# A change to a kernel

A Trainium2 kernel in Tile for eight cores. Each change is traced through the code before it is run; then its result is given, and at the end why.

## The reference

~~~python
import numpy as np
import jax
import jax.numpy as jnp
def _softmax(x, axis=-1):
    return jax.nn.softmax(x, axis=axis)
def _gelu(x):
    return jax.nn.gelu(x, approximate=True)
def _silu(x):
    return jax.nn.silu(x)
def _sigmoid(x):
    return jax.nn.sigmoid(x)
def _layernorm(x, axis=-1, eps=1e-05):
    m = jnp.mean(x, axis=axis, keepdims=True)
    v = jnp.var(x, axis=axis, keepdims=True)
    return (x - m) / jnp.sqrt(v + eps)
def _scatter_add(tgt, idx, src, axis=0):
    return tgt.at[idx].add(src)
def _segment_sum(src, seg, n):
    return jax.ops.segment_sum(src, seg, n)
kernel_name = 'mk_xattn_ffn_d1_seqx_r8_4abb95'
def setup_float32(seed: int=0):
    np.random.seed(seed)
    _w = jnp.asarray
    def _rec_inputs():
        import jax
        import jax.numpy as jnp
        _rk = jax.random.key(0)
        x = 0.0003765 + 1 * jax.random.normal(jax.random.fold_in(_rk, 1), (8, 128, 256), jnp.float32)
        _lenS = 128 - jax.random.randint(jax.random.fold_in(_rk, 7), (8,), 0, max(1, 128 // 4) + 1, jnp.int32)
        _lenS2 = 128 - jax.random.randint(jax.random.fold_in(_rk, 8), (8,), 0, max(1, 128 // 4) + 1, jnp.int32)
        _ctx_2048P = jax.random.normal(jax.random.fold_in(_rk, 11), (8, 16, 256), jnp.float32)
        _ctx_2048c = jax.random.dirichlet(jax.random.fold_in(_rk, 511), 0.3 * jnp.ones((16,), jnp.float32), (8, 128))
        _ctx_2048t = jnp.einsum('bsk,bkd->bsd', _ctx_2048c, _ctx_2048P)
        _ctx_2048t = _ctx_2048t * jax.lax.rsqrt(jnp.mean(jnp.square(_ctx_2048t)) + 1e-12) * 0.953939
        ctx_2048 = -0.000292821 + 1.00034 * (_ctx_2048t + 0.3 * jax.random.normal(jax.random.fold_in(_rk, 611), (8, 128, 256), jnp.float32))
        return (x, ctx_2048)
    x, ctx_2048 = _rec_inputs()
    def _L0_xattn_setup():
        import jax, jax.numpy as jnp
        import numpy as np
        key = jax.random.key(0)
        k1, k2, k3, k4, k5 = jax.random.split(key, 5)
        B, D_MODEL, L = (2, 128, 256)
        HEAD_DIM = 8
        H = D_MODEL // HEAD_DIM
        return {'k': jax.random.normal(k1, (B, D_MODEL, L), dtype=jnp.float32), 'v': jax.random.normal(k2, (B, D_MODEL, L), dtype=jnp.float32), 'q': jax.random.normal(k3, (B, D_MODEL, L), dtype=jnp.float32), 'ssm_kernel': jax.random.normal(k4, (H, L), dtype=jnp.float32), 'D': jax.random.normal(k5, (H,), dtype=jnp.float32), 'head_dim': HEAD_DIM}
    _L0_xattn_all = _L0_xattn_setup()
    _L0_xattn_in = {k: v for k, v in _L0_xattn_all.items() if k in ('ssm_kernel', 'D')}
    del _L0_xattn_all
    def _L0_ffn_setup():
        import jax, jax.numpy as jnp
        import numpy as np
        H, F, E, K = (256, 128, 16, 4)
        ROUTED_SCALE = 1.0
        key = jax.random.key(0)
        ks = jax.random.split(key, 9)
        s = 0.02
        return {'x': jax.random.normal(ks[0], (4, 64, H), jnp.float32), 'router_w': jax.random.normal(ks[1], (E, H), jnp.float32) * s, 'router_bias': jnp.zeros((E,), jnp.float32), 'expert_gate_w': jax.random.normal(ks[2], (E, F, H), jnp.float32) * s, 'expert_up_w': jax.random.normal(ks[3], (E, F, H), jnp.float32) * s, 'expert_down_w': jax.random.normal(ks[4], (E, H, F), jnp.float32) * s, 'shared_gate_w': jax.random.normal(ks[5], (F, H), jnp.float32) * s, 'shared_up_w': jax.random.normal(ks[6], (F, H), jnp.float32) * s, 'shared_down_w': jax.random.normal(ks[7], (H, F), jnp.float32) * s}
    _L0_ffn_all = _L0_ffn_setup()
    _L0_ffn_in = {k: v for k, v in _L0_ffn_all.items() if k in ('router_w', 'router_bias', 'expert_gate_w', 'expert_up_w', 'expert_down_w', 'shared_gate_w', 'shared_up_w', 'shared_down_w')}
    del _L0_ffn_all
    return {'x': x, 'ctx_2048': ctx_2048, 'L0_xattn_ssm_kernel': _L0_xattn_in['ssm_kernel'], 'L0_xattn_D': _L0_xattn_in['D'], 'L0_ffn_router_w': _L0_ffn_in['router_w'], 'L0_ffn_router_bias': _L0_ffn_in['router_bias'], 'L0_ffn_expert_gate_w': _L0_ffn_in['expert_gate_w'], 'L0_ffn_expert_up_w': _L0_ffn_in['expert_up_w'], 'L0_ffn_expert_down_w': _L0_ffn_in['expert_down_w'], 'L0_ffn_shared_gate_w': _L0_ffn_in['shared_gate_w'], 'L0_ffn_shared_up_w': _L0_ffn_in['shared_up_w'], 'L0_ffn_shared_down_w': _L0_ffn_in['shared_down_w']}
def reference_float32(x, ctx_2048, L0_xattn_ssm_kernel, L0_xattn_D, L0_ffn_router_w, L0_ffn_router_bias, L0_ffn_expert_gate_w, L0_ffn_expert_up_w, L0_ffn_expert_down_w, L0_ffn_shared_gate_w, L0_ffn_shared_up_w, L0_ffn_shared_down_w):
    import jax
    import jax.numpy as jnp
    def _L0_xattn_ref(k, v, q, ssm_kernel, D, head_dim):
        import jax, jax.numpy as jnp
        import numpy as np
        B, HD, L = k.shape
        H = HD // head_dim
        fft_size = 2 * L
        k_ = k.reshape(B, H, head_dim, L)
        v_ = v.reshape(B, H, head_dim, L)
        q_ = q.reshape(B, H, head_dim, L)
        kv = jnp.einsum('bhil,bhjl->bijhl', k_, v_)
        kv_f = jnp.fft.rfft(kv, n=fft_size)
        kernel_f = jnp.fft.rfft(ssm_kernel, n=fft_size)
        y = jnp.fft.irfft(kv_f * kernel_f, n=fft_size)[..., :L]
        out = y + kv * D[None, None, None, :, None]
        out = jnp.einsum('bijhl,bhil->bjhl', out, q_)
        out = jnp.transpose(out, (0, 2, 1, 3)).reshape(B, H * head_dim, L)
        return out.astype(k.dtype)
    def _L0_ffn_ref(x, router_w, router_bias, expert_gate_w, expert_up_w, expert_down_w, shared_gate_w, shared_up_w, shared_down_w):
        import jax, jax.numpy as jnp
        import numpy as np
        H, F, E, K = (256, 128, 16, 4)
        ROUTED_SCALE = 1.0
        orig_shape = x.shape
        h = x.reshape(-1, orig_shape[-1])
        T = h.shape[0]
        logits = h @ router_w.T
        scores = jax.nn.sigmoid(logits)
        choice = scores + router_bias[None, :]
        _, topk_idx = jax.lax.top_k(choice, K)
        topk_w = jnp.take_along_axis(scores, topk_idx, axis=1)
        topk_w = topk_w / (topk_w.sum(-1, keepdims=True) + 1e-20)
        topk_w = topk_w * ROUTED_SCALE
        comb = jnp.zeros((T, E), h.dtype).at[jnp.arange(T)[:, None], topk_idx].set(topk_w)
        g = jnp.einsum('th,efh->tef', h, expert_gate_w)
        u = jnp.einsum('th,efh->tef', h, expert_up_w)
        a = jax.nn.silu(g) * u
        routed = jnp.einsum('tef,te,ehf->th', a, comb, expert_down_w)
        shared = jax.nn.silu(h @ shared_gate_w.T) * (h @ shared_up_w.T) @ shared_down_w.T
        return (routed + shared).reshape(orig_shape)
    x = x + _L0_xattn_ref(ctx_2048, ctx_2048, _layernorm(x, axis=-1), L0_xattn_ssm_kernel, L0_xattn_D, 8)
    x = x + _L0_ffn_ref(_layernorm(x, axis=-1), L0_ffn_router_w, L0_ffn_router_bias, L0_ffn_expert_gate_w, L0_ffn_expert_up_w, L0_ffn_expert_down_w, L0_ffn_shared_gate_w, L0_ffn_shared_up_w, L0_ffn_shared_down_w)
    return x
_drawn_inputs = setup_float32
def setup_float32(seed=0):
    import zlib
    import numpy as np
    out = dict(_drawn_inputs(seed))
    spreads = {'L0_ffn_router_bias': (0.0, 0.8)}
    factors = {'L0_ffn_router_w': 8.0,
     'L0_ffn_expert_gate_w': 8.0,
     'L0_ffn_expert_up_w': 8.0,
     'L0_ffn_expert_down_w': 8.0,
     'L0_ffn_shared_gate_w': 8.0,
     'L0_ffn_shared_up_w': 8.0,
     'L0_ffn_shared_down_w': 8.0}
    for name, (base, spread) in spreads.items():
        noise = np.random.default_rng([zlib.crc32(name.encode()), seed]).standard_normal(out[name].shape)
        drawn = base * np.exp(spread * noise) if base else spread * noise
        out[name] = jnp.asarray(drawn.astype(out[name].dtype))
    for name, factor in factors.items():
        out[name] = (out[name] * factor).astype(out[name].dtype)
    return out
def setup_inputs():
    return {k: jnp.asarray(v).astype(jnp.bfloat16) for k, v in setup_float32(0).items()}
def reference(**inputs):
    out = reference_float32(**{k: v.astype(jnp.float32) for k, v in inputs.items()})
    return jax.tree.map(lambda v: v.astype(jnp.bfloat16), out)
~~~

## The kernel

This version passes the check below.

~~~python
import concourse.bass as bass
from concourse import mybir
from concourse.libnrt import PhysicalAddress, get_dma_mask_from_physical, logical_to_physical_core_id
BF = mybir.dt.bfloat16
F32 = mybir.dt.float32
ALU = mybir.AluOpType
ACTF = mybir.ActivationFunctionType
ET = mybir.EngineType
G = [list(range(8))]
MESH = ("core_a", "core_b", "hbm")
def input_shard_spec():
    return {
        "x": (None, MESH, None),
        "ctx_2048": (None, MESH, None),
        "L0_xattn_ssm_kernel": (MESH, None),
        "L0_xattn_D": (MESH,),
        "L0_ffn_expert_gate_w": (MESH, None, None),
        "L0_ffn_expert_up_w": (MESH, None, None),
        "L0_ffn_expert_down_w": (MESH, None, None),
        "L0_ffn_shared_gate_w": (MESH, None),
        "L0_ffn_shared_up_w": (MESH, None),
        "L0_ffn_shared_down_w": (MESH, None),
    }
def kernel(tc, ins, outs):
    nc = tc.nc
    with tc.sbuf_pool(name="sb", bufs=1) as sb, tc.tile_pool(
        name="dram", bufs=1, space=bass.MemoryType.DRAM
    ) as dp, tc.psum_pool(name="ps", bufs=1) as ps, tc.manual_schedule(
        engines={ET.PE, ET.Activation, ET.DVE, ET.Pool, ET.SP}
    ):
        body(tc, nc, ins, outs, sb, dp, ps)
def body(tc, nc, ins, outs, sb, dp, ps):
    out = outs[0]
    x, ctx = ins["x"], ins["ctx_2048"]
    ker, Dw = ins["L0_xattn_ssm_kernel"], ins["L0_xattn_D"]
    rw, rb = ins["L0_ffn_router_w"], ins["L0_ffn_router_bias"]
    gw, uw, dw = (ins["L0_ffn_expert_%s_w" % n] for n in ("gate", "up", "down"))
    sgw, suw, sdw = (ins["L0_ffn_shared_%s_w" % n] for n in ("gate", "up", "down"))
    mm = nc.tensor.matmul
    def T(shape, name, dt=BF, **kw):
        return sb.tile(shape, dt, name=name, **kw)
    def big(shape, dt, name):
        return ps.tile(shape, dt, name=name, tag="big", bufs=6)
    c_sb = T([128, 256], "c_sb")
    x_sb = T([128, 256], "x_sb")
    nc.sync.dma_start(out=c_sb[:], in_=ctx[:, :, :].rearrange("b c l -> (b c) l"))
    nc.sync.dma_start(out=x_sb[:], in_=x[:, :, :].rearrange("b c l -> (b c) l"))
    kap = ker[:, :]
    scr = dp.tile([2, 256], BF, name="scr")
    sap = scr[:]
    wg = T([128, 2, 256], "wg")
    wu = T([128, 2, 256], "wu")
    wd = T([128, 2, 256], "wd")
    TT = [T([128, 256], "TT%d" % h) for h in range(2)]
    nc.gpsimd.dma_start(out=scr[:], in_=bass.AP(kap.tensor, kap.offset, [[0, 2], [1, 256]]))
    nc.sync.dma_start(out=TT[1][:], in_=bass.AP(kap.tensor, kap.offset + 129, [[1, 128], [1, 256]]))
    nc.sync.dma_start(out=wg[:], in_=gw[:, :, :].rearrange("e f h -> f e h"))
    nc.sync.dma_start(out=wu[:], in_=uw[:, :, :].rearrange("e f h -> f e h"))
    nc.sync.dma_start(out=TT[0][:], in_=bass.AP(sap.tensor, sap.offset + 129, [[1, 128], [1, 256]]))
    nc.sync.dma_start(out=wd[:], in_=dw[:, :, :].rearrange("e (p c) f -> p e (c f)", c=2))
    sn = T([32, 640], "sn")
    nc.sync.dma_start(out=sn[0:16, 0:256], in_=sgw[:, :])
    nc.sync.dma_start(out=sn[0:16, 256:512], in_=suw[:, :])
    nc.sync.dma_start(out=sn[0:32, 512:640], in_=sdw[:, :])
    idf = T([128, 128], "idf")
    ridf = T([128, 128], "ridf")
    eps = T([128, 1], "eps", F32)
    neg1 = T([128, 128], "neg1")
    nc.vector.memset(neg1[:], -1.0)
    nc.vector.memset(idf[:], 0.0)
    nc.vector.memset(eps[:], 1e-5)
    nc.vector.memset(ridf[:], 0.0)
    nidf = T([128, 128], "nidf")
    nc.vector.memset(nidf[:], 0.0)
    junk = T([128, 1], "junk", F32)
    nc.scalar.activation(junk[:], eps[:], ACTF.Sqrt)
    D_sb = T([128, 2], "D_sb")
    nc.gpsimd.dma_start(out=D_sb[:], in_=Dw[:].partition_broadcast(128))
    nc.gpsimd.affine_select(out=idf[:], in_=idf[:], compare_op=ALU.not_equal, fill=1.0, base=0, pattern=[[-1, 128]], channel_multiplier=1)
    nc.gpsimd.affine_select(out=ridf[:], in_=ridf[:], compare_op=ALU.not_equal, fill=1.0, base=-127, pattern=[[1, 128]], channel_multiplier=1)
    nc.gpsimd.affine_select(out=nidf[:], in_=nidf[:], compare_op=ALU.not_equal, fill=-1.0, base=0, pattern=[[-1, 128]], channel_multiplier=1)
    eid = T([128, 16], "eid", mybir.dt.int32)
    nc.gpsimd.iota(eid[:], pattern=[[1, 16]], base=0, channel_multiplier=0)
    rw_sb = T([16, 256], "rw_sb")
    nc.gpsimd.dma_start(out=rw_sb[:], in_=rw[:, :])
    rb_sb = T([128, 16], "rb_sb")
    nc.gpsimd.dma_start(out=rb_sb[:], in_=rb[:].partition_broadcast(128))
    perm = T([128, 128], "perm")
    nc.vector.tensor_copy(perm[:].rearrange("p (c b) -> p c b", c=16), idf[:].rearrange("p (b c) -> p c b", b=8))
    dmy = [ps.tile([128, 512], F32, name="dmy", tag="sm", bufs=1)]
    def warm(n, w=128):
        for _ in range(n):
            mm(dmy[0][:, 0:w], lhsT=neg1[:, 0:128], rhs=neg1[:, 0:w], start=True, stop=True)
    cr = T([128, 256], "cr")
    ca = c_sb[:]
    nc.vector.tensor_copy(cr[:].rearrange("p (h s) -> p h s", h=2), bass.AP(ca.tensor, ca.offset + 127, [list(ca.ap[0]), [128, 2], [-1, 128]]))
    st1 = T([128, 1, 6], "st1", F32)
    mv1 = T([128, 2], "mv1", F32)
    rs1 = T([128, 1], "rs1", F32)
    nc.vector.bn_stats(st1[:, 0, :], x_sb[:])
    nc.vector.bn_aggr(mv1[:], st1[:])
    warm(17)
    cT_ps = big([128, 2, 128], F32, "cT_ps")
    for h in range(2):
        mm(cT_ps[:, h, :], lhsT=cr[:, h * 128:(h + 1) * 128], rhs=perm[:], start=True, stop=True)
    cT = T([128, 2, 2, 8, 8], "cT")
    nc.scalar.copy(cT[:].rearrange("p h x i b -> p h (x i b)"), cT_ps[:])
    nc.scalar.activation(rs1[:], mv1[:, 1:2], ACTF.Sqrt, bias=eps[:, 0:1])
    def maskT(hh):
        nc.gpsimd.affine_select(out=TT[hh][:, 0:128], in_=TT[hh][:, 0:128], compare_op=ALU.is_ge, fill=0.0, base=-127, pattern=[[1, 128]], channel_multiplier=1)
    dI = T([128, 128], "dI")
    kv = [[T([128, 8, 8, 8], "kv%d%d" % (h, hh)) for hh in range(2)] for h in range(2)]
    def mkkv(h, hh):
        nc.vector.tensor_tensor(
            out=kv[h][hh][:], in0=cT[:, h, hh].unsqueeze(2).to_broadcast([128, 8, 8, 8]),
            in1=cT[:, h, hh].unsqueeze(1).to_broadcast([128, 8, 8, 8]), op=ALU.mult)
    maskT(1)
    wgu = [T([128, 512], "wgu%d" % p) for p in range(2)]
    wdn = [T([128, 256 + 96 * p], "wdn%d" % p) for p in range(2)]
    def wT_g(e, tp):
        for k in range(2):
            nc.tensor.transpose(tp[:, k * 128:(k + 1) * 128], wg[:, e, k * 128:(k + 1) * 128], idf[:])
    def wT_u(e, tp):
        for k in range(2):
            nc.tensor.transpose(tp[:, 256 + k * 128:384 + k * 128], wu[:, e, k * 128:(k + 1) * 128], idf[:])
    def ev_gu(e, tp):
        nc.scalar.copy(wgu[e][:], tp[:, 0:512])
    def wT_d(e, tp):
        for k in range(2):
            nc.tensor.transpose(tp[:, e * 256 + k * 128:e * 256 + 128 + k * 128], wd[:, e, k * 128:(k + 1) * 128], idf[:])
    def ev_d(e, tp):
        nc.scalar.copy(wdn[e][:, 0:256].rearrange("f (p c) -> f c p", c=2), tp[:, e * 256:e * 256 + 256].rearrange("f (c p) -> f c p", c=2))
    yb = [[T([128, 512], "yb%d%d" % (h, hh)) for hh in range(2)] for h in range(2)]
    P = [T([128, 8, 2, 8, 8], "P%d" % h) for h in range(2)]
    qT = T([128, 2, 2, 8, 8], "qT")
    ys = {}
    def conv(h, hh):
        y = ys[h, hh] = big([128, 512], F32, "y%d%d" % (h, hh))
        r = [kv[hf][hh][:].rearrange("p i j b -> p (i j b)") for hf in range(2)]
        if h == 0:
            mm(y[:], lhsT=TT[hh][:, 0:128], rhs=r[0], start=True, stop=True)
        else:
            mm(y[:], lhsT=TT[hh][:, 128:256], rhs=r[0], start=True, stop=False)
            mm(y[:], lhsT=TT[hh][:, 0:128], rhs=r[1], start=False, stop=True)
    def evac(h, hh):
        nc.scalar.copy(yb[h][hh][:], ys[h, hh][:])
    def prod(h, hh, psum=False):
        src = (ys if psum else {(h, hh): yb[h][hh]})[h, hh][:].rearrange("p (i j b) -> p i j b", i=8, j=8)
        nc.vector.tensor_tensor(
            out=P[h][:, :, hh], in0=src, in1=qT[:, h, hh].unsqueeze(2).to_broadcast([128, 8, 8, 8]), op=ALU.mult)
    Wgu = [T([128, 8, 512], "Wgu%d" % p) for p in range(2)]
    Wd = [T([128, 8, 256 + 96 * p], "Wd%d" % p) for p in range(2)]
    every = T([128, 8, 256], "every")
    nc.vector.memset(every[:, 1:8, :], 0.0)
    x1 = [ps.tile([128, 128], F32, name="x1_%d" % h, tag=t, bufs=1) for h, t in enumerate(("acc", "sm"))]
    def x1mm(h):
        mm(x1[h][:], lhsT=perm[:], rhs=x_sb[:, h * 128:(h + 1) * 128], start=True, stop=False)
        for i in range(8):
            mm(x1[h][:], lhsT=P[h][:, i].rearrange("p x j b -> p (x j b)"), rhs=idf[:], start=False, stop=(i == 7))
    outs_ = [Wgu[0], Wgu[1], Wd[0], Wd[1], every]
    with tc.collective(replica_groups=G, shared_outs=[o[:] for o in outs_], sems=5) as cc:
        sems = cc.sems
        def ag(i, src):
            n = cc.remote_dma_broadcast_einops(outs_[i][:], src[:], remote_sem=sems[i], repeat="R p f -> S p R f")
            cc.wait_inc(sems[i], n, acquire=[outs_[i][:]])
        mkkv(0, 1)
        warm(6)
        wpA = big([128, 512], BF, "wpA")
        wT_g(0, wpA)
        warm(2)
        wT_u(0, wpA)
        nc.gpsimd.tensor_tensor(out=dI[:], in0=ridf[:], in1=D_sb[:, 0:1].to_broadcast([128, 128]), op=ALU.mult)
        maskT(0)
        nc.gpsimd.tensor_tensor(out=TT[0][:, 0:128], in0=TT[0][:, 0:128], in1=dI[:], op=ALU.add)
        nc.vector.reciprocal(rs1[:], rs1[:])
        nb1 = T([128, 1], "nb1", F32)
        nc.vector.tensor_scalar(out=nb1[:], in0=mv1[:, 0:1], scalar1=rs1[:, 0:1], scalar2=-1.0, op0=ALU.mult, op1=ALU.mult)
        q_sb = T([128, 256], "q_sb")
        nc.scalar.activation(q_sb[:], x_sb[:], ACTF.Identity, bias=nb1[:, 0:1], scale=rs1[:, 0:1])
        ev_gu(0, wpA)
        nc.vector.scalar_tensor_tensor(out=TT[1][:, 0:128], in0=ridf[:], scalar=D_sb[:, 1:2], in1=TT[1][:, 0:128], op0=ALU.mult, op1=ALU.add)
        mkkv(1, 1)
        ag(0, wgu[0])
        conv(0, 1)
        mkkv(0, 0)
        mkkv(1, 0)
        evac(0, 1)
        qT_ps = big([128, 2, 128], F32, "qT_ps")
        for h in range(2):
            mm(qT_ps[:, h, :], lhsT=q_sb[:, h * 128:(h + 1) * 128], rhs=perm[:], start=True, stop=True)
        nc.vector.tensor_copy(qT[:].rearrange("p h x i b -> p h (x i b)"), qT_ps[:])
        wpB = big([128, 512], BF, "wpB")
        wT_g(1, wpB)
        wT_u(1, wpB)
        conv(1, 1)
        evac(1, 1)
        conv(0, 0)
        conv(1, 0)
        evac(1, 0)
        prod(0, 1)
        prod(0, 0, psum=True)
        prod(1, 1)
        prod(1, 0)
        ev_gu(1, wpB)
        wpD = big([128, 512], BF, "wpD")
        wT_d(0, wpD)
        wT_d(1, wpD)
        wpS = big([128, 128], BF, "wpS")
        for k in range(4):
            nc.tensor.transpose(wpS[:, k * 16:16 + k * 16], sn[0:16, k * 128:(k + 1) * 128], idf[0:16, 0:16])
        nc.tensor.transpose(wpS[:, 64:96], sn[0:32, 512:640], idf[0:32, 0:32])
        for k in range(2):
            nc.tensor.transpose(wpS[:, 96 + k * 16:112 + k * 16], rw_sb[0:16, k * 128:(k + 1) * 128], idf[0:16, 0:16])
        rwT = T([128, 2, 16], "rwT")
        nc.vector.tensor_copy(rwT[:].rearrange("p k e -> p (k e)"), wpS[:, 96:128])
        ag(1, wgu[1])
        x1mm(0)
        st2 = T([128, 2, 6], "st2", F32)
        mv2 = T([128, 2], "mv2", F32)
        rs2 = T([128, 1], "rs2", F32)
        rsb = T([128, 1], "rsb")
        x1b = T([128, 256], "x1b")
        nc.vector.bn_stats(st2[:, 0, :], x1[0][:])
        nc.scalar.copy(x1b[:, 0:128], x1[0][:])
        ev_d(0, wpD)
        ag(2, wdn[0])
        x1mm(1)
        nc.vector.bn_stats(st2[:, 1, :], x1[1][:])
        nc.vector.bn_aggr(mv2[:], st2[:])
        nc.scalar.copy(x1b[:, 128:256], x1[1][:])
        nc.scalar.activation(rs2[:], mv2[:, 1:2], ACTF.Sqrt, bias=eps[:, 0:1])
        nc.scalar.activation(junk[:], eps[:], ACTF.Silu)
        with nc.allow_low_precision(reason="matmul operand"):
            nc.vector.reciprocal(rsb[:], rs2[:])
        hc = big([128, 2, 128], F32, "hc")
        mhi = mv2[:, 0:1].bitcast(BF)[:, 1:2]
        for k in range(2):
            mm(hc[:, k, :], lhsT=x1b[:, k * 128:(k + 1) * 128], rhs=idf[:], start=True, stop=False)
            mm(hc[:, k, :], lhsT=mhi.to_broadcast([128, 128]), rhs=nidf[:], start=False, stop=True)
        rbc = big([128, 128], F32, "rbc")
        mm(rbc[:], lhsT=rsb[:, 0:1].to_broadcast([128, 128]), rhs=idf[:], start=True, stop=True)
        hT = T([128, 2, 128], "hT")
        hcs = T([128, 2, 128], "hcs", F32)
        nc.vector.tensor_copy(hcs[:], hc[:])
        nc.vector.tensor_tensor(out=hT[:], in0=hcs[:], in1=rbc[:].unsqueeze(1).to_broadcast([128, 2, 128]), op=ALU.mult)
        ev_d(1, wpD)
        nc.scalar.copy(wdn[1][:, 256:352], wpS[:, 0:96])
        ag(3, wdn[1])
        rbt = T([128, 16], "rbt", F32)
        nc.vector.scalar_tensor_tensor(out=rbt[:], in0=eid[:], scalar=-(2.0 ** -22), in1=rb_sb[:], op0=ALU.mult, op1=ALU.add)
        lg = ps.tile([128, 16], F32, name="lg", tag="sm", bufs=1)
        for k in range(2):
            mm(lg[:], lhsT=hT[:, k, :], rhs=rwT[:, k, :], start=(k == 0), stop=(k == 1))
        th = T([128, 16], "th", F32)
        sc = T([128, 16], "sc", F32)
        ch = T([128, 16], "ch", F32)
        m8 = T([128, 8], "m8", F32)
        wsel = T([128, 16], "wsel", F32)
        den = T([128, 1], "den", F32)
        comb = T([128, 16], "comb")
        nc.scalar.activation(th[:], lg[:], ACTF.Tanh, scale=0.5)
        nc.vector.tensor_scalar(out=sc[:], in0=th[:], scalar1=0.5, scalar2=0.5, op0=ALU.mult, op1=ALU.add)
        nc.vector.tensor_tensor(out=ch[:], in0=sc[:], in1=rbt[:], op=ALU.add)
        nc.vector.max(m8[:], ch[:])
        nc.vector.scalar_tensor_tensor(out=wsel[:], in0=ch[:], scalar=m8[:, 3:4], in1=sc[:], op0=ALU.is_ge, op1=ALU.mult, accum_out=den[:])
        nc.vector.tensor_scalar(out=den[:], in0=den[:], scalar1=1e-20, scalar2=None, op0=ALU.add)
        nc.vector.reciprocal(den[:], den[:])
        nc.vector.tensor_scalar(out=comb[:], in0=wsel[:], scalar1=den[:, 0:1], scalar2=None, op0=ALU.mult)
        acc = ps.tile([128, 256], F32, name="acco", tag="acc", bufs=1)
        f = "p a b -> p (a b)"
        def wcol(e, o, k):
            r, p = divmod(e, 2)
            return Wgu[p][:, r, o + k * 128:o + (k + 1) * 128]
        def gu(es, nm):
            n = len(es)
            if n == 4:
                g = big([128, n, 128], F32, "g" + nm)[:]
                u = big([128, n, 128], F32, "u" + nm)[:]
            else:
                t = big([128, 2 * n, 128], F32, "gu" + nm)
                g, u = t[:, 0:n, :], t[:, n:2 * n, :]
            for t, o in ((g, 0), (u, 256)):
                for j, e in enumerate(es):
                    for k in range(2):
                        mm(t[:, j, :], lhsT=wcol(e, o, k), rhs=hT[:, k, :], start=(k == 0), stop=(k == 1))
            return g, u
        def cbm(es, nm):
            cb = big([128, 4, 128], F32, "cb" + nm)
            for j, e in enumerate(es):
                mm(cb[:, j, :], lhsT=comb[:, e:e + 1].to_broadcast([128, 128]), rhs=idf[:], start=True, stop=True)
            return cb
        def cbev(cb, nm):
            t = T([128, 4, 128], "cbs" + nm)
            nc.scalar.copy(t[:].rearrange(f), cb[:].rearrange(f))
            return t
        def silu(g, nm):
            t = T([128, g.shape[1], 128], "sg" + nm)
            nc.scalar.activation(t[:], g, ACTF.Silu)
            return t
        def mul(a_, b_, nm):
            t = T([128, a_.shape[1], 128], nm)
            nc.vector.tensor_tensor(out=t[:], in0=a_, in1=b_, op=ALU.mult)
            return t
        def down(es, a, first=False, last=False):
            for j, e in enumerate(es):
                r, p = divmod(e, 2)
                mm(acc[:], lhsT=a[:, j, :], rhs=Wd[p][:, r, 0:256], start=first and j == 0, stop=last and j == len(es) - 1)
        E = [[0, 2, 4, 6], [8, 10, 12, 14], [1, 3, 5, 7], [9, 11, 13, 15]]
        g0, u0 = gu(E[0], "0")
        sg0 = silu(g0, "0")
        g1, u1 = gu(E[1], "1")
        sg1 = silu(g1, "1")
        cb0 = cbm(E[0], "0")
        cs0 = cbev(cb0, "0")
        t0 = mul(sg0[:], u0, "t0")
        cb1 = cbm(E[1], "1")
        cs1 = cbev(cb1, "1")
        a0 = mul(t0[:], cs0[:], "a0")
        t1 = mul(sg1[:], u1, "t1")
        a1 = mul(t1[:], cs1[:], "a1")
        g2, u2 = gu(E[2], "2")
        sg2 = silu(g2, "2")
        cb2 = cbm(E[2], "2")
        cs2 = cbev(cb2, "2")
        t2 = mul(sg2[:], u2, "t2")
        a2 = mul(t2[:], cs2[:], "a2")
        cb3 = cbm(E[3], "3")
        cs3 = cbev(cb3, "3")
        down(E[0], a0, first=True)
        sT = T([128, 4, 8, 16], "sT")
        nc.gpsimd.tensor_copy(sT[:], Wd[1][:, :, 256:320].rearrange("p r (t f) -> p t r f", t=4))
        ga, ua = gu(E[3][0:2], "3a")
        sga = silu(ga, "3a")
        wa = mul(ua, cs3[:, 0:2, :], "w3a")
        aa = mul(wa[:], sga[:], "a3a")
        gs = big([128, 2, 128], F32, "gs")
        for t in range(2):
            for k in range(2):
                mm(gs[:, t, :], lhsT=sT[:, t * 2 + k].rearrange("p r f -> p (r f)"), rhs=hT[:, k, :], start=(k == 0), stop=(k == 1))
        sgs = T([128, 128], "sgs")
        nc.scalar.activation(sgs[:], gs[:, 0, :], ACTF.Silu)
        ash = T([128, 128], "ash")
        nc.vector.tensor_tensor(out=ash[:], in0=sgs[:], in1=gs[:, 1, :], op=ALU.mult)
        gb, ub = gu(E[3][2:4], "3b")
        sgb = silu(gb, "3b")
        wb = mul(ub, cs3[:, 2:4, :], "w3b")
        ab = mul(wb[:], sgb[:], "a3b")
        down(E[1], a1)
        down(E[2], a2)
        mm(acc[:], lhsT=ash[:], rhs=Wd[1][:, :, 320:352], start=False, stop=False)
        down(E[3][0:2], aa)
        down(E[3][2:4], ab, last=True)
        nc.vector.tensor_tensor(out=every[:, 0, :], in0=acc[:], in1=x1b[:], op=ALU.add)
        for arm in tc.SwitchCoreId([ET.Pool], n=128):
            r = arm.logical % 8
            home = PhysicalAddress.from_phys(logical_to_physical_core_id(arm.logical - r))
            if r == 0:
                src = [logical_to_physical_core_id(arm.logical + i) for i in range(1, 8)]
                n = sum(get_dma_mask_from_physical(p, home.phys).bit_count() for p in src)
                cc.wait_inc(sems[4], n, acquire=[every[:]])
            else:
                cc.remote_dma(
                    every[:, r, :], every[:, 0, :], remote_sem=sems[4], pid=home.pnc, routing_id=home.rid,
                    dma_engine_mask=get_dma_mask_from_physical(arm.pa.phys, home.phys))
    nc.sync.dma_start(out=out[:, :, :].rearrange("b (r c) l -> c b r l", r=8), in_=every[:])
~~~

## The check

Each version is built for the chip and then run in the instruction-level simulator with its race detector on. The run must end, and the outputs must be finite and agree with the reference within bounds. A version can fail by a data race, a semaphore race, a deadlock, NaN or inf, wrong values, a read of memory that it has not written, or a refusal by the build. The simulator fills memory that was never written with NaN and refuses most reads of bytes that still belong to an earlier tile. Tile gives a tile its slot at its first write; tiles of one tag take their slots in the order in which the code first writes them, while other ready work may be reordered; a deadlock over slots is found when the kernel is built. The race detector takes semaphore waits and drains, with what follows from them, as order. Queue order serves between TensorE's matmuls and transposes, except in the row-tile case below; on another engine it does not order a compute instruction's write after an earlier compute instruction's read, whatever the distance. It also counts as data races, when nothing orders them, two engines on one PSUM bank and 32-partition quadrant, reads included; two matmuls from different row tiles of one tiling mode into one bank and quadrant; and two Pool instructions in which different Q7 cores both read or both write the same 16 partitions, the cores being counted from each operand's start partition. A wait on an engine's compute instruction covers its earlier compute instructions. Most reads of SBUF or PSUM bytes last written under another tensor's name are refused, padding included.

## Change 1, to the kernel above

~~~diff
--- before.py
+++ after.py
@@ -73,12 +73,16 @@
     nidf = T([128, 128], "nidf")
     nc.vector.memset(nidf[:], 0.0)
     junk = T([128, 1], "junk", F32)
+    every = T([128, 8, 256], "every")
+    nc.vector.memset(every[:, 1:8, :], 0.0)
     nc.scalar.activation(junk[:], eps[:], ACTF.Sqrt)
     D_sb = T([128, 2], "D_sb")
     nc.gpsimd.dma_start(out=D_sb[:], in_=Dw[:].partition_broadcast(128))
     nc.gpsimd.affine_select(out=idf[:], in_=idf[:], compare_op=ALU.not_equal, fill=1.0, base=0, pattern=[[-1, 128]], channel_multiplier=1)
     nc.gpsimd.affine_select(out=ridf[:], in_=ridf[:], compare_op=ALU.not_equal, fill=1.0, base=-127, pattern=[[1, 128]], channel_multiplier=1)
     nc.gpsimd.affine_select(out=nidf[:], in_=nidf[:], compare_op=ALU.not_equal, fill=-1.0, base=0, pattern=[[-1, 128]], channel_multiplier=1)
+    comb = T([128, 4, 32], "comb")
+    nc.vector.memset(comb[:], 0.0)
     eid = T([128, 16], "eid", mybir.dt.int32)
     nc.gpsimd.iota(eid[:], pattern=[[1, 16]], base=0, channel_multiplier=0)
     rw_sb = T([16, 256], "rw_sb")
@@ -150,15 +154,13 @@
             out=P[h][:, :, hh], in0=src, in1=qT[:, h, hh].unsqueeze(2).to_broadcast([128, 8, 8, 8]), op=ALU.mult)
     Wgu = [T([128, 8, 512], "Wgu%d" % p) for p in range(2)]
     Wd = [T([128, 8, 256 + 96 * p], "Wd%d" % p) for p in range(2)]
-    every = T([128, 8, 256], "every")
-    nc.vector.memset(every[:, 1:8, :], 0.0)
     x1 = [ps.tile([128, 128], F32, name="x1_%d" % h, tag=t, bufs=1) for h, t in enumerate(("acc", "sm"))]
     def x1mm(h):
         mm(x1[h][:], lhsT=perm[:], rhs=x_sb[:, h * 128:(h + 1) * 128], start=True, stop=False)
         for i in range(8):
             mm(x1[h][:], lhsT=P[h][:, i].rearrange("p x j b -> p (x j b)"), rhs=idf[:], start=False, stop=(i == 7))
     outs_ = [Wgu[0], Wgu[1], Wd[0], Wd[1], every]
-    with tc.collective(replica_groups=G, shared_outs=[o[:] for o in outs_], sems=5) as cc:
+    with tc.collective(replica_groups=G, shared_outs=[o[:] for o in outs_], sems=6) as cc:
         sems = cc.sems
         def ag(i, src):
             n = cc.remote_dma_broadcast_einops(outs_[i][:], src[:], remote_sem=sems[i], repeat="R p f -> S p R f")
@@ -169,26 +171,24 @@
         wT_g(0, wpA)
         warm(2)
         wT_u(0, wpA)
+        ev_gu(0, wpA)
         nc.gpsimd.tensor_tensor(out=dI[:], in0=ridf[:], in1=D_sb[:, 0:1].to_broadcast([128, 128]), op=ALU.mult)
         maskT(0)
         nc.gpsimd.tensor_tensor(out=TT[0][:, 0:128], in0=TT[0][:, 0:128], in1=dI[:], op=ALU.add)
         nc.vector.reciprocal(rs1[:], rs1[:])
-        nb1 = T([128, 1], "nb1", F32)
-        nc.vector.tensor_scalar(out=nb1[:], in0=mv1[:, 0:1], scalar1=rs1[:, 0:1], scalar2=-1.0, op0=ALU.mult, op1=ALU.mult)
+        nc.vector.scalar_tensor_tensor(out=TT[1][:, 0:128], in0=ridf[:], scalar=D_sb[:, 1:2], in1=TT[1][:, 0:128], op0=ALU.mult, op1=ALU.add)
         q_sb = T([128, 256], "q_sb")
-        nc.scalar.activation(q_sb[:], x_sb[:], ACTF.Identity, bias=nb1[:, 0:1], scale=rs1[:, 0:1])
-        ev_gu(0, wpA)
-        nc.vector.scalar_tensor_tensor(out=TT[1][:, 0:128], in0=ridf[:], scalar=D_sb[:, 1:2], in1=TT[1][:, 0:128], op0=ALU.mult, op1=ALU.add)
+        nc.vector.tensor_scalar(out=q_sb[:], in0=x_sb[:], scalar1=mv1[:, 0:1], scalar2=rs1[:, 0:1], op0=ALU.subtract, op1=ALU.mult)
         mkkv(1, 1)
         ag(0, wgu[0])
         conv(0, 1)
         mkkv(0, 0)
-        mkkv(1, 0)
         evac(0, 1)
         qT_ps = big([128, 2, 128], F32, "qT_ps")
         for h in range(2):
             mm(qT_ps[:, h, :], lhsT=q_sb[:, h * 128:(h + 1) * 128], rhs=perm[:], start=True, stop=True)
         nc.vector.tensor_copy(qT[:].rearrange("p h x i b -> p h (x i b)"), qT_ps[:])
+        mkkv(1, 0)
         wpB = big([128, 512], BF, "wpB")
         wT_g(1, wpB)
         wT_u(1, wpB)
@@ -248,6 +248,7 @@
         ag(3, wdn[1])
         rbt = T([128, 16], "rbt", F32)
         nc.vector.scalar_tensor_tensor(out=rbt[:], in0=eid[:], scalar=-(2.0 ** -22), in1=rb_sb[:], op0=ALU.mult, op1=ALU.add)
+        nc.vector.tensor_scalar(out=rbt[:], in0=rbt[:], scalar1=0.5, scalar2=None, op0=ALU.add)
         lg = ps.tile([128, 16], F32, name="lg", tag="sm", bufs=1)
         for k in range(2):
             mm(lg[:], lhsT=hT[:, k, :], rhs=rwT[:, k, :], start=(k == 0), stop=(k == 1))
@@ -257,21 +258,21 @@
         m8 = T([128, 8], "m8", F32)
         wsel = T([128, 16], "wsel", F32)
         den = T([128, 1], "den", F32)
-        comb = T([128, 16], "comb")
         nc.scalar.activation(th[:], lg[:], ACTF.Tanh, scale=0.5)
+        nc.vector.scalar_tensor_tensor(out=ch[:], in0=th[:], scalar=0.5, in1=rbt[:], op0=ALU.mult, op1=ALU.add)
         nc.vector.tensor_scalar(out=sc[:], in0=th[:], scalar1=0.5, scalar2=0.5, op0=ALU.mult, op1=ALU.add)
-        nc.vector.tensor_tensor(out=ch[:], in0=sc[:], in1=rbt[:], op=ALU.add)
         nc.vector.max(m8[:], ch[:])
         nc.vector.scalar_tensor_tensor(out=wsel[:], in0=ch[:], scalar=m8[:, 3:4], in1=sc[:], op0=ALU.is_ge, op1=ALU.mult, accum_out=den[:])
         nc.vector.tensor_scalar(out=den[:], in0=den[:], scalar1=1e-20, scalar2=None, op0=ALU.add)
         nc.vector.reciprocal(den[:], den[:])
-        nc.vector.tensor_scalar(out=comb[:], in0=wsel[:], scalar1=den[:, 0:1], scalar2=None, op0=ALU.mult)
-        acc = ps.tile([128, 256], F32, name="acco", tag="acc", bufs=1)
+        nc.vector.tensor_scalar(
+            out=comb[:].rearrange("t (p r) k -> t p r k", p=2)[:, :, :, 0:4], in0=wsel[:].rearrange("t (r q p) -> t p r q", r=2, q=4),
+            scalar1=den[:, 0:1], scalar2=None, op0=ALU.mult)
         f = "p a b -> p (a b)"
         def wcol(e, o, k):
             r, p = divmod(e, 2)
             return Wgu[p][:, r, o + k * 128:o + (k + 1) * 128]
-        def gu(es, nm):
+        def gu(es, nm, mid=None):
             n = len(es)
             if n == 4:
                 g = big([128, n, 128], F32, "g" + nm)[:]
@@ -283,12 +284,21 @@
                 for j, e in enumerate(es):
                     for k in range(2):
                         mm(t[:, j, :], lhsT=wcol(e, o, k), rhs=hT[:, k, :], start=(k == 0), stop=(k == 1))
+                if o == 0 and mid is not None:
+                    mid()
             return g, u
-        def cbm(es, nm):
-            cb = big([128, 4, 128], F32, "cb" + nm)
-            for j, e in enumerate(es):
-                mm(cb[:, j, :], lhsT=comb[:, e:e + 1].to_broadcast([128, 128]), rhs=idf[:], start=True, stop=True)
-            return cb
+        def cbm():
+            ct = big([128, 128], F32, "ct")
+            mm(ct[:], lhsT=comb[:].rearrange("t j k -> t (j k)"), rhs=idf[:], start=True, stop=True)
+            cts = T([128, 128], "cts")
+            nc.scalar.copy(cts[:], ct[:])
+            cb = [ps.tile([128, 4, 128], F32, name="cb%d" % j, tag=t, bufs=n) for j, (t, n) in enumerate((("acc", 1), ("sm", 1), ("big", 6), ("big", 6)))]
+            def go():
+                for q in range(4):
+                    for j in range(4):
+                        pp = slice(32 * j, 32 * j + 32)
+                        mm(cb[j][:, q, :], lhsT=idf[pp, 32 * j + q:32 * j + q + 1].to_broadcast([32, 128]), rhs=cts[pp, :], start=True, stop=True)
+            return cb, go
         def cbev(cb, nm):
             t = T([128, 4, 128], "cbs" + nm)
             nc.scalar.copy(t[:].rearrange(f), cb[:].rearrange(f))
@@ -301,65 +311,72 @@
             t = T([128, a_.shape[1], 128], nm)
             nc.vector.tensor_tensor(out=t[:], in0=a_, in1=b_, op=ALU.mult)
             return t
-        def down(es, a, first=False, last=False):
+        def down(es, a, halves=(0, 1), first=False):
             for j, e in enumerate(es):
                 r, p = divmod(e, 2)
-                mm(acc[:], lhsT=a[:, j, :], rhs=Wd[p][:, r, 0:256], start=first and j == 0, stop=last and j == len(es) - 1)
+                for h in halves:
+                    mm(acc[h][:], lhsT=a[:, j, :], rhs=Wd[p][:, r, h * 128:(h + 1) * 128], start=first and j == 0, stop=False)
         E = [[0, 2, 4, 6], [8, 10, 12, 14], [1, 3, 5, 7], [9, 11, 13, 15]]
         g0, u0 = gu(E[0], "0")
         sg0 = silu(g0, "0")
+        ub0 = T([128, 4, 128], "ub0")
+        nc.scalar.copy(ub0[:], u0)
         g1, u1 = gu(E[1], "1")
         sg1 = silu(g1, "1")
-        cb0 = cbm(E[0], "0")
-        cs0 = cbev(cb0, "0")
-        t0 = mul(sg0[:], u0, "t0")
-        cb1 = cbm(E[1], "1")
-        cs1 = cbev(cb1, "1")
-        a0 = mul(t0[:], cs0[:], "a0")
+        t0 = mul(sg0[:], ub0[:], "t0")
         t1 = mul(sg1[:], u1, "t1")
+        cb, cbgo = cbm()
+        g2, u2 = gu(E[2], "2", mid=cbgo)
+        sg2 = silu(g2, "2")
+        cs3 = cbev(cb[3], "3")
+        cs1 = cbev(cb[1], "1")
+        cs2 = cbev(cb[2], "2")
+        a0 = mul(t0[:], cb[0][:], "a0")
+        t2 = mul(sg2[:], u2, "t2")
         a1 = mul(t1[:], cs1[:], "a1")
-        g2, u2 = gu(E[2], "2")
-        sg2 = silu(g2, "2")
-        cb2 = cbm(E[2], "2")
-        cs2 = cbev(cb2, "2")
-        t2 = mul(sg2[:], u2, "t2")
-        a2 = mul(t2[:], cs2[:], "a2")
-        cb3 = cbm(E[3], "3")
-        cs3 = cbev(cb3, "3")
-        down(E[0], a0, first=True)
+        ga, ua = gu(E[3][0:2], "3a")
         sT = T([128, 4, 8, 16], "sT")
         nc.gpsimd.tensor_copy(sT[:], Wd[1][:, :, 256:320].rearrange("p r (t f) -> p t r f", t=4))
-        ga, ua = gu(E[3][0:2], "3a")
+        gb, ub = gu(E[3][2:4], "3b")
         sga = silu(ga, "3a")
+        sgb = silu(gb, "3b")
         wa = mul(ua, cs3[:, 0:2, :], "w3a")
-        aa = mul(wa[:], sga[:], "a3a")
+        wb = mul(ub, cs3[:, 2:4, :], "w3b")
+        acc = [ps.tile([128, 128], F32, name="acco%d" % h, tag=t, bufs=1) for h, t in enumerate(("acc", "sm"))]
+        down(E[0], a0, first=True)
+        a2 = mul(t2[:], cs2[:], "a2")
+        down(E[1], a1)
         gs = big([128, 2, 128], F32, "gs")
         for t in range(2):
             for k in range(2):
                 mm(gs[:, t, :], lhsT=sT[:, t * 2 + k].rearrange("p r f -> p (r f)"), rhs=hT[:, k, :], start=(k == 0), stop=(k == 1))
         sgs = T([128, 128], "sgs")
         nc.scalar.activation(sgs[:], gs[:, 0, :], ACTF.Silu)
+        aa = mul(wa[:], sga[:], "a3a")
+        ab = mul(wb[:], sgb[:], "a3b")
         ash = T([128, 128], "ash")
         nc.vector.tensor_tensor(out=ash[:], in0=sgs[:], in1=gs[:, 1, :], op=ALU.mult)
-        gb, ub = gu(E[3][2:4], "3b")
-        sgb = silu(gb, "3b")
-        wb = mul(ub, cs3[:, 2:4, :], "w3b")
-        ab = mul(wb[:], sgb[:], "a3b")
-        down(E[1], a1)
         down(E[2], a2)
-        mm(acc[:], lhsT=ash[:], rhs=Wd[1][:, :, 320:352], start=False, stop=False)
-        down(E[3][0:2], aa)
-        down(E[3][2:4], ab, last=True)
-        nc.vector.tensor_tensor(out=every[:, 0, :], in0=acc[:], in1=x1b[:], op=ALU.add)
+        for h in range(2):
+            down(E[3][0:2], aa, halves=(h,))
+            down(E[3][2:4], ab, halves=(h,))
+            mm(acc[h][:], lhsT=ash[:], rhs=Wd[1][:, 4 * h:4 * h + 4, 320:352], start=False, stop=True)
+            nc.vector.tensor_tensor(out=every[:, 0, h * 128:(h + 1) * 128], in0=acc[h][:], in1=x1b[:, h * 128:(h + 1) * 128], op=ALU.add)
+        parts = [(slice(0, 128), 0, 0), (slice(0, 64), 1, 0), (slice(64, 128), 1, 1)]
         for arm in tc.SwitchCoreId([ET.Pool], n=128):
             r = arm.logical % 8
             home = PhysicalAddress.from_phys(logical_to_physical_core_id(arm.logical - r))
             if r == 0:
                 src = [logical_to_physical_core_id(arm.logical + i) for i in range(1, 8)]
                 n = sum(get_dma_mask_from_physical(p, home.phys).bit_count() for p in src)
-                cc.wait_inc(sems[4], n, acquire=[every[:]])
+                cc.wait_inc(sems[4], 2 * n, acquire=[every[0:64]])
+                cc.wait_inc(sems[5], n, acquire=[every[64:128]])
             else:
-                cc.remote_dma(
-                    every[:, r, :], every[:, 0, :], remote_sem=sems[4], pid=home.pnc, routing_id=home.rid,
-                    dma_engine_mask=get_dma_mask_from_physical(arm.pa.phys, home.phys))
-    nc.sync.dma_start(out=out[:, :, :].rearrange("b (r c) l -> c b r l", r=8), in_=every[:])
+                for pp, h, m in parts:
+                    cs_ = slice(h * 128, h * 128 + 128)
+                    cc.remote_dma(
+                        every[pp, r, cs_], every[pp, 0, cs_], remote_sem=sems[4 + m], pid=home.pnc, routing_id=home.rid,
+                        dma_engine_mask=get_dma_mask_from_physical(arm.pa.phys, home.phys))
+    o = out[:, :, :].rearrange("b (r c) l -> c b r l", r=8)
+    for m in range(2):
+        nc.sync.dma_start(out=o[8 * m:8 * m + 8], in_=every[64 * m:64 * m + 64])
~~~

### Trace

1. The hunks in order:
 - `every` and its memset move up. `comb` becomes [128, 4, 32], zeroed by VectorE.
 - `sems=5` becomes `sems=6`.
 - `ev_gu(0, wpA)` moves earlier. `q_sb` moves from ScalarE to VectorE and `nb1` goes. `mkkv(1, 0)` moves behind the `qT` copy.
 - `rbt` gains 0.5, and `ch` is formed from `th`. `comb` is written in a permuted layout.
 - `gu` gains `mid`. `cbm` becomes one transposing matmul (`ct`, `cts`) and 16 K=32 matmuls into four tiles, on tags "acc", "sm", "big", "big".
 - `acc` becomes two [128, 128] tiles on "acc" and "sm". The expert phase is reordered and `ub0` is added.
 - The final exchange becomes three transfers on `sems[4]` and `sems[5]`, and the output DMA becomes two.

2. Early part: is a value read before it is written? `ev_gu(0, wpA)` follows `wT_g` and `wT_u`, so `wgu[0]` is complete for `ag(0, wgu[0])`. `q_sb` computes (x − `mv1[:, 0:1]`) · `rs1`, with `rs1` already inverted two lines above. Both pointer scalars are F32, one dtype, as the Trainium skill's Vector engine page requires of two scalars in one instruction. `mkkv(1, 0)` still precedes `conv(1, 0)`, the only reader of `kv[1][0]`. On VectorE the `qT` copy waits for `qT_ps`, which needs `q_sb`, issued earlier. No cycle arises.

3. Router values. Before: ch = (0.5·th + 0.5) + rbt. Now: ch = 0.5·th + (rbt + 0.5). They differ only in fp32 rounding. The 2^-22 tie term may round when the bias sum is above 2, but the biases are spread draws, so an exact tie would be accidental. `sc` is unchanged and is still written before `wsel` reads it.

4. Does the `comb` permutation match E? The input `"t (r q p) -> t p r q"` gives e = 8r + 2q + p. The output row is j = 2p + r, with k = q.
 - j=0 (p=0, r=0): 0, 2, 4, 6 = E[0].
 - j=1 (p=0, r=1): 8, 10, 12, 14 = E[1].
 - j=2 (p=1, r=0): 1, 3, 5, 7 = E[2].
 - j=3: 9, 11, 13, 15 = E[3].

 Columns 4 to 31 hold the zeros of `nc.vector.memset(comb[:], 0.0)`, so the 128-column `lhsT` of `ct` is fully written.

5. Broadcast matmuls. `ct` row 32j+k holds comb[t, j, k], and `cts` keeps it exactly in bf16. For j=0, q=0, lhsT is column 0 of `idf[0:32]`, one at row 0, so every output row is `cts` row 0. For j=2, q=1 it is column 65 of rows 64 to 95, one at row 65, giving `cts[65]` = comb[t, 2, 1] = expert 3 = E[2][1]. For j=3, q=3 it is row 99, which is expert 15. The values are right. Start partitions 0, 32, 64 and 96 are legal row tiles.

6. Do different row tiles meet in one bank? Row tile j writes only `cb[j]`, and the four tiles are live at once: one in "acc", one in "sm", two in "big". Each tile is [128, 4, 128] F32 = 2048 bytes, one whole bank, so there are four banks. The Trainium skill's PSUM page reports a collision for different row tiles in one bank × quadrant; that pairing does not occur here. Each q has `start=True` on its own columns, and nothing accumulates across q, so clearing the bank's bits harms no sum. Earlier and later tenants of these banks are separated by their readers: `lg` by `th`, `x1[0]` by its copy and statistics, `cb[0]` by `a0`, `cb[1]` by `cs1`.

7. Slots of "big", six of them. First-write order from the expert phase: g0, u0, g1, u1, ct, g2 fill six. Then `mid` runs after the g half, so cb2, cb3, u2, gu3a, gu3b and gs follow. Against the tiles six back:
 - cb2 needs g0 freed by `sg0`, cb3 needs u0 freed by the `ub0` copy, and u2 needs g1 freed by `sg1`.
 - gu3a, gu3b and gs need in turn no more than u1 freed by `t1`, ct freed by the `cts` copy, and g2 freed by `sg2`.

 ScalarE order is th, sg0, ub0, sg1, cts, sg2, cs3, cs1, cs2, sga, sgb, sgs. VectorE order after `comb` is t0, t1, a0, t2, a1, wa, wb, a2, aa, ab, ash. `t1` needs sg1 and u1 only; `cts` needs `ct`, which needs `comb`, which is earlier on VectorE than `t0`. No release waits for a later TensorE instruction.

8. Tags with one buffer. "acc": x1_0, cb0, acco0. "sm": dmy, x1_1, lg, cb1, acco1. The first `down(E[0])` comes after `a0` and `cs1` in the code, and neither depends on it. The bank total stays 6 + 1 + 1 = 8.

9. Operands and shared banks. `a0` has one PSUM input (`cb[0]`), with `t0` in SBUF. `t1` and `t2` read one PSUM tensor each, and `wa` and `wb` read `ua` and `ub` with `cs3` in SBUF. ga and ua share a bank, read by ScalarE and VectorE; Tile orders two engines on one bank within a tensor, with `sga` before `wa` in the code. `gs` goes the same way, `sgs` before `ash`. No GpSimd instruction touches PSUM.

10. Split accumulator. `down(E[0], a0, first=True)` starts each of `acc[0]` and `acc[1]` once, at j=0, in separate banks. E[1], E[2] and both halves of E[3] follow without start, and the shared matmul stops each. For h=1 its rhs is `Wd[1][:, 4:8, 320:352]`, i.e. columns 128 to 255 of the former 256. VectorE may read `acc[0]` while TensorE writes `acc[1]`, in a different bank.

11. Exchange counts. Each of seven senders issues part (0:128, h=0) and part (0:64, h=1) on `sems[4]`, and part (64:128, h=1) on `sems[5]`. With n the sum of mask bits, `sems[4]` receives 2n and `sems[5]` receives n, equal to the waits. Could the narrower part post fewer increments? The DMA page says that SWDGE engines post whatever the shape, and 64 partitions divide by 16; how the masked remote form behaves is not spelled out, but the mask is the same expression for all three parts. No intermediate value is waited on, so mixed arrivals cannot satisfy a wait early.

12. Does the second output DMA read rows 64 to 127, columns 0 to 127, unprotected? Those bytes are announced on `sems[4]`, while that wait acquires `every[0:64]` only. The Pool sequence waits `sems[4]` first and `sems[5]` second. The DMA of `every[64:128]` depends on the second wait, and a wait on an engine's compute instruction covers its earlier compute instructions. The gap closes.

13. Output indexing. `perm` gives partition 8c + b. Slice `o[8:16]` is c = 8..15, partitions 64 to 127, which is the second half. The three parts tile all 128 × 256 elements of row r exactly once. The moved memset of `every` still precedes the collective.

14. Space grows by about 1 KiB per partition (`ub0`, `cts`, a larger `comb`, less `nb1` and the old `cbs0`), which is small.

15. Weighing: no fault was found. The riskiest new accesses are the row-tiled broadcasts and the crossed acquire of `every[64:128]`. The first closes with `mm(cb[j][:, q, :], ...)`, one bank per row tile. The second closes with the order of the two `cc.wait_inc` lines on Pool. The residual doubt is the builder's handling of partial acquires and 64-partition remote transfers. The forecast is a pass.

Verdict before the run: it passes the check (chance of passing: 82 in 100).

### Result

The version passed the check.

## Why change 1 passed

A near version gave wrong values:

~~~text
AssertionError: relative error 9.311197e-01 > 2e-2
assert 0.9311197447746024 < 0.02
~~~

From that version to this one (the hunks that bear on the fault; 10 others are left out):

~~~diff
--- before.py
+++ after.py
@@ -340,16 +353,15 @@
         sgs = T([128, 128], "sgs")
         nc.scalar.activation(sgs[:], gs[:, 0, :], ACTF.Silu)
+        aa = mul(wa[:], sga[:], "a3a")
+        ab = mul(wb[:], sgb[:], "a3b")
         ash = T([128, 128], "ash")
         nc.vector.tensor_tensor(out=ash[:], in0=sgs[:], in1=gs[:, 1, :], op=ALU.mult)
-        gb, ub = gu(E[3][2:4], "3b")
-        sgb = silu(gb, "3b")
-        wb = mul(ub, cs3[:, 2:4, :], "w3b")
-        ab = mul(wb[:], sgb[:], "a3b")
-        down(E[1], a1)
         down(E[2], a2)
-        mm(acc[:], lhsT=ash[:], rhs=Wd[1][:, :, 320:352], start=False, stop=False)
-        down(E[3][0:2], aa)
-        down(E[3][2:4], ab, last=True)
-        nc.vector.tensor_tensor(out=every[:, 0, :], in0=acc[:], in1=x1b[:], op=ALU.add)
+        for h in range(2):
+            down(E[3][0:2], aa, halves=(h,))
+            down(E[3][2:4], ab, halves=(h,))
+            mm(acc[h][:], lhsT=ash[:], rhs=Wd[1][:, 4 * h:4 * h + 4, 320:352], start=False, stop=True)
+            nc.vector.tensor_tensor(out=every[:, 0, h * 128:(h + 1) * 128], in0=acc[h][:], in1=x1b[:, h * 128:(h + 1) * 128], op=ALU.add)
+        parts = [(slice(0, 128), 0, 0), (slice(0, 64), 1, 0), (slice(64, 128), 1, 1)]
         for arm in tc.SwitchCoreId([ET.Pool], n=128):
             r = arm.logical % 8
@@ -358,8 +370,13 @@
                 src = [logical_to_physical_core_id(arm.logical + i) for i in range(1, 8)]
                 n = sum(get_dma_mask_from_physical(p, home.phys).bit_count() for p in src)
-                cc.wait_inc(sems[4], n, acquire=[every[:]])
+                cc.wait_inc(sems[4], 2 * n, acquire=[every[0:64]])
+                cc.wait_inc(sems[5], n, acquire=[every[64:128]])
             else:
-                cc.remote_dma(
-                    every[:, r, 0:32], every[:, 0, 0:32], remote_sem=sems[4], pid=home.pnc, routing_id=home.rid,
-                    dma_engine_mask=get_dma_mask_from_physical(arm.pa.phys, home.phys))
-    nc.sync.dma_start(out=out[:, :, :].rearrange("b (r c) l -> c b r l", r=8), in_=every[:])
+                for pp, h, m in parts:
+                    cs_ = slice(h * 128, h * 128 + 128)
+                    cc.remote_dma(
+                        every[pp, r, cs_], every[pp, 0, cs_], remote_sem=sems[4 + m], pid=home.pnc, routing_id=home.rid,
+                        dma_engine_mask=get_dma_mask_from_physical(arm.pa.phys, home.phys))
+    o = out[:, :, :].rearrange("b (r c) l -> c b r l", r=8)
+    for m in range(2):
+        nc.sync.dma_start(out=o[8 * m:8 * m + 8], in_=every[64 * m:64 * m + 64])
~~~

The place easiest to break is the split return to the home core. Part `(slice(0, 128), 0, 0)` writes partitions 64 to 127 too, but counts on `sems[4]`, whose wait acquires only `every[0:64]`. By default `cc.wait_inc` executes nothing and holds no engine: it makes this core's later accesses of the buffers in `acquire=` wait for the count. So the output DMA of `every[64:128]` waits by itself only for `sems[5]`. The loop `for m in range(2)` saves it: both DMAs are on `nc.sync`, and the m=0 DMA waits for 2n on `sems[4]` first. The Trainium skill's DMA page puts such a wait on the issuing sequencer before dispatch, so m=1 issues after it.

Coverage holds as well: column half 0 goes whole, and half 1 goes as two 64-partition parts, so all 256 columns of row r arrive once. Each sender uses `sems[4]` twice and `sems[5]` once, matching 2n and n.

The near version sends only `every[:, r, 0:32]` from `every[:, 0, 0:32]`. On the home core, 224 of 256 columns of rows 1 to 7 keep the zeros of `every[:, 1:8, :]`, 49/64 of the output. Its count n was still met, so it ended with finite wrong values, relative error 0.931.

On a chip. No chip run of this version is shown, and a pass in the simulator leaves that open.

The trace in hindsight. Steps 11 and 13 decided it: counts and full coverage. Step 12 asked the right question but closed it falsely: "The Pool sequence waits `sems[4]` first" is untrue, since by default `cc.wait_inc` executes nothing; the SP order of the two output DMAs closes it. Step 15 repeats the fault where it credits "the order of the two `cc.wait_inc` lines on Pool". Step 14's "about 1 KiB" is 476 bytes by the declared shapes: 1024 + 256 + 224 − 4 − 1024. Step 3's "may round when the bias sum is above 2" has the wrong threshold: fp32 spacing in [2, 4) is exactly 2^-22, so the tie term in that sum begins to round at 4. Step 11 rested partly on a guess about the masked remote form; the pass settles for the simulator that the 2n and n counts are met.

To carry over. When a remote transfer is split over slices and semaphores, check that the parts cover every element sent before, and that each later read is held for every count its bytes arrive on, for example by its own acquire or by an earlier waiting instruction on the same issuing queue.
